# A change to a kernel

A Trainium2 kernel in Tile for eight cores. Each change is traced through the code before it is run; then its result is given, and at the end why.

## The inputs

From the reference program:

~~~python
kernel_name = 'mk_seq_preln_d1_jaxref_r8_8f780b'
~~~

The reference program's inputs, by name, type and shape, before any split over the cores:

~~~text
L0_attn_x: bfloat16 [4, 1024, 128]
L0_attn_ln_w: bfloat16 [128]
L0_attn_ln_b: bfloat16 [128]
L0_attn_wq: bfloat16 [16, 128, 8]
L0_attn_wk: bfloat16 [16, 128, 8]
L0_attn_wv: bfloat16 [16, 128, 8]
L0_attn_wo: bfloat16 [128, 128]
L0_ffn_rw: bfloat16 [8, 128]
L0_ffn_rb: bfloat16 [8]
L0_ffn_w1: bfloat16 [8, 128, 512]
L0_ffn_b1: bfloat16 [8, 512]
L0_ffn_w2: bfloat16 [8, 512, 128]
L0_ffn_b2: bfloat16 [8, 128]
L0_ffn_sw1: bfloat16 [128, 512]
L0_ffn_sb1: bfloat16 [512]
L0_ffn_sw2: bfloat16 [512, 128]
L0_ffn_sb2: bfloat16 [128]
~~~

## The kernel

This version passes the check below.

~~~python
from concourse import mybir, bass
F32 = mybir.dt.float32
BF = mybir.dt.bfloat16
H16 = mybir.dt.float16
U32 = mybir.dt.uint32
I32 = mybir.dt.int32
ACT = mybir.ActivationFunctionType
ALU = mybir.AluOpType
AX = mybir.AxisListType
ET = mybir.EngineType
EPS = 1e-5
CAP = 512.0
SC = 1.0 / (8.0 ** 0.5)
SLO, SHI = 1e-30, 1e30
PAY = 68
def input_shard_spec():
    return {"L0_attn_x": (("core_a", "core_b"), None, None)}
def kernel(tc, ins, outs):
    nc = tc.nc
    pid = nc.partition_id()
    par = pid % 2
    V, G, PE, S = nc.vector, nc.gpsimd, nc.tensor, nc.scalar
    with tc.tile_pool(name="sb", bufs=1) as sb, \
            tc.tile_pool(name="wk", bufs=2) as wk, \
            tc.tile_pool(name="pp", bufs=8) as ppool, \
            tc.tile_pool(name="ps", bufs=1, space=bass.MemoryType.PSUM) as ps:
        xd = ins["L0_attn_x"]
        x_k = sb.tile([128, 8, 128], BF, name="x_k")
        x_o = sb.tile([128, 4, 128], BF, name="x_o")
        x_rows = xd[0]
        x_par = x_rows.rearrange("(t p two) d -> two p t d", two=2, p=128)
        x_blk = x_rows.rearrange("(k p) d -> p k d", p=128)
        nc.sync.dma_start(out=x_k[:, 0:2], in_=x_blk[:, 0:2])
        nc.scalar.dma_start(out=x_k[:, 2:4], in_=x_blk[:, 2:4])
        lnwb = sb.tile([128, 2], BF, name="lnwb")
        nc.sync.dma_start(out=lnwb[:, 0:1], in_=ins["L0_attn_ln_w"][:].rearrange("(p o) -> p o", o=1))
        nc.sync.dma_start(out=lnwb[:, 1:2], in_=ins["L0_attn_ln_b"][:].rearrange("(p o) -> p o", o=1))
        wraw = {}
        for nm, eng in (("q", nc.scalar), ("k", nc.sync), ("v", nc.sync)):
            w = sb.tile([128, 16, 8], BF, name="wraw_" + nm)
            eng.dma_start(out=w[:], in_=ins["L0_attn_w" + nm][:].rearrange("h d e -> d h e"))
            wraw[nm] = w[:].rearrange("p h e -> p (h e)")
        nc.sync.dma_start(out=x_k[:, 4:8], in_=x_blk[:, 4:8])
        nc.sync.dma_start(out=x_o[:], in_=x_par[bass.ds(par, 1)].rearrange("o p t d -> p (o t) d"))
        wo_raw = sb.tile([128, 128], BF, name="wo_raw")
        nc.sync.dma_start(out=wo_raw[:], in_=ins["L0_attn_wo"][:])
        rw_raw = sb.tile([8, 128], BF, name="rw_raw")
        nc.sync.dma_start(out=rw_raw[:], in_=ins["L0_ffn_rw"][:])
        rb_bc = sb.tile([128, 8], BF, name="rb_bc")
        nc.sync.dma_start(out=rb_bc[:], in_=ins["L0_ffn_rb"][:].rearrange("(o e) -> o e", o=1).broadcast_to([128, 8]))
        w1r = sb.tile([128, 9, 512], BF, name="w1r")
        w1l = sb.tile([128, 9, 512], BF, name="w1l")
        b1r = sb.tile([9, 512], BF, name="b1r")
        w2r = sb.tile([128, 9, 4, 128], BF, name="w2r")
        b2blk = sb.tile([128, 4, 128], BF, name="b2blk")
        nc.sync.dma_start(out=w1r[:, 0:8, :], in_=ins["L0_ffn_w1"][:].rearrange("e d f -> d e f"))
        nc.sync.dma_start(out=w1l[:, 0:8, :], in_=ins["L0_ffn_w1"][:, 127:128, :].rearrange("e o f -> o e f").broadcast_to([128, 8, 512]))
        nc.sync.dma_start(out=w1r[:, 8, :], in_=ins["L0_ffn_sw1"][:])
        nc.sync.dma_start(out=w1l[:, 8, :], in_=ins["L0_ffn_sw1"][127:128, :].broadcast_to([128, 512]))
        nc.sync.dma_start(out=b1r[0:8, :], in_=ins["L0_ffn_b1"][:])
        nc.sync.dma_start(out=b1r[8:9, :], in_=ins["L0_ffn_sb1"][:].rearrange("(o f) -> o f", o=1))
        nc.sync.dma_start(out=w2r[:, 0:8], in_=ins["L0_ffn_w2"][:].rearrange("e (c p) d -> p e c d", c=4))
        nc.sync.dma_start(out=w2r[:, 8], in_=ins["L0_ffn_sw2"][:].rearrange("(c p) d -> p c d", c=4))
        G.memset(b2blk[:], 0.0)
        for t in range(4):
            nc.sync.dma_start(out=b2blk[32 * t:32 * t + 8, t, :], in_=ins["L0_ffn_b2"][:])
            nc.sync.dma_start(out=b2blk[32 * t + 8:32 * t + 9, t, :], in_=ins["L0_ffn_sb2"][:].rearrange("(o f) -> o f", o=1))
        mhalf = sb.tile([128, 4], F32, name="mhalf")
        epsb = sb.tile([128, 1], F32, name="epsb")
        sd = sb.tile([128, 2], F32, name="sd")
        dmy = sb.tile([128, 1], F32, name="dmy")
        jmp = sb.tile([128, 128], F32, name="jmp")
        bi = sb.tile([128, 16], F32, name="bi")
        mi = sb.tile([128, 64], F32, name="mi")
        iota8 = sb.tile([128, 8], F32, name="iota8")
        id16 = sb.tile([128, 128], H16, name="id16")
        bml = sb.tile([128, 16], F32, name="bml")
        bm = sb.tile([128, 16], H16, name="bm")
        BM = sb.tile([128, 16, 128], H16, name="BM")
        ln_wb = sb.tile([128, 2], F32, name="ln_wb")
        cm2 = sb.tile([128, 2, 64], BF, name="cm2")
        zz = sb.tile([128, 512], BF, name="zz")
        VA = sb.tile([128, 8, 16, 10], H16, name="VA")
        pz = [sb.tile([128, 16, 128], BF, name="pz%d" % i) for i in range(2)]
        m127 = sb.tile([128, 2], F32, name="m127")
        id32 = sb.tile([128, 128], F32, name="id32")
        strict_m1 = sb.tile([128, 128], BF, name="strict_m1")
        incl_m1 = sb.tile([128, 128], BF, name="incl_m1")
        Mp = sb.tile([128, 4, 32], BF, name="Mp")
        onesb = sb.tile([128, 128], BF, name="onesb")
        smask = sb.tile([128, 8, 16], BF, name="smask")
        idb = sb.tile([128, 128], BF, name="idb")
        cmask = sb.tile([128, 64], BF, name="cmask")
        def consts_a():
            G.iota(bi[:], pattern=[[-8, 16]], base=0, channel_multiplier=1, allow_small_or_imprecise_dtypes=True)
            G.iota(jmp[:], pattern=[[1, 128]], base=0, channel_multiplier=-1, allow_small_or_imprecise_dtypes=True)
            G.iota(mi[:], pattern=[[2, 64]], base=0, channel_multiplier=-1, allow_small_or_imprecise_dtypes=True)
            G.iota(iota8[:], pattern=[[1, 8]], base=0, channel_multiplier=0, allow_small_or_imprecise_dtypes=True)
            V.memset(zz[:], 0.0)
            V.memset(mhalf[:], -0.5)
            V.memset(epsb[:], EPS * EPS / (1.0 + EPS))
            V.memset(VA[:, :, :, 8:9], 1.0)
            V.tensor_single_scalar(bml[:], bi[:], 7.0, op=ALU.is_le)
            V.scalar_tensor_tensor(bm[:], bi[:], 0.0, bml[:], ALU.is_ge, ALU.mult)
            V.tensor_single_scalar(id16[:], jmp[:], 0.0, op=ALU.is_equal)
            V.tensor_copy(BM[:, 0:8], bm[:, 0:8].unsqueeze(2).broadcast_to([128, 8, 128]))
            G.tensor_copy(BM[:, 8:16], bm[:, 8:16].unsqueeze(2).broadcast_to([128, 8, 128]))
        def consts_b():
            V.tensor_single_scalar(cm2[:, 0, :], mi[:], 0.0, op=ALU.is_ge)
            V.tensor_single_scalar(cm2[:, 1, :], mi[:], -1.0, op=ALU.is_ge)
            V.tensor_copy(cmask[:], cm2[:, bass.ds(par, 1), :].rearrange("p o f -> p (o f)"))
            V.tensor_copy(idb[:], id16[:])
        def consts_e():
            V.tensor_single_scalar(m127[:, 1:2], jmp[:, 0:1], -126.5, op=ALU.is_le)
            V.tensor_single_scalar(m127[:, 0:1], jmp[:, 0:1], -126.5, op=ALU.is_ge)
            V.tensor_single_scalar(id32[:], jmp[:], 0.0, op=ALU.is_equal)
        def consts_f():
            G.tensor_scalar(strict_m1[:], jmp[:], 0.0, 1.0, ALU.is_gt, ALU.subtract)
            G.tensor_scalar(incl_m1[:], jmp[:], 0.0, 1.0, ALU.is_ge, ALU.subtract)
            G.memset(onesb[:], 1.0)
            G.memset(Mp[:], 0.0)
            G.memset(smask[:], 1.0)
            G.memset(smask[:, :, 0:1], 0.0)
        KT = sb.tile([128, 1024], H16, name="KT")
        QBD = sb.tile([128, 4, 16, 128], H16, name="QBD")
        zx = sb.tile([128, 4, 128], F32, name="zx")
        x1 = sb.tile([128, 4, 128], F32, name="x1")
        uT = sb.tile([128, 512], H16, name="uT")
        mine = sb.tile([128, PAY], BF, name="mine")
        rwT = sb.tile([128, 8], F32, name="rwT")
        w1c = sb.tile([128, 9, 4, 128], H16, name="w1c")
        prepd = {}
        def go(f, *a):
            for _ in f(*a) or ():
                pass
        def prep_lnA(t, agg=True):
            st = wk.tile([128, 2, 6], F32, name="st")
            mv = wk.tile([128, 2, 2], F32, name="mv")
            for i in range(2):
                V.bn_stats(st[:, i, :], x_k[:, 2 * t + i, :])
            prepd[t] = (st, mv)
            if agg:
                prep_lnA2(t)
        def prep_lnA2(t):
            st, mv = prepd[t]
            for i in range(2):
                V.bn_aggr(mv[:, i, :], st[:, i, :])
            rs = wk.tile([128, 2], F32, name="rs")
            prepd[t] = (mv, rs)
            if t > 1:
                prep_eps(t)
        def prep_eps(t):
            mv = prepd[t][0]
            V.tensor_single_scalar(mv[:, :, 1], mv[:, :, 1], EPS * EPS / (1.0 + EPS), op=ALU.add)
        def prep_sd(t):
            mv, rs = prepd[t]
            S.activation(sd[:], mv[:, :, 1], ACT.Sqrt, bias=epsb[:])
        def prep_rs(t):
            V.reciprocal(prepd[t][1][:], sd[:])
        def prep_pow(t):
            mv, rs = prepd[t]
            G.tensor_tensor(rs[:], mv[:, :, 1], mhalf[:, 0:2], ALU.pow)
        yns = {}
        def prep_lnB(t, eng=None, ii=(0, 1)):
            eng = eng or (V if t < 2 else G)
            mv, rs = prepd[t]
            if 0 in ii:
                yns[t] = wk.tile([128, 2, 128], H16, name="yn")
            for i in ii:
                eng.tensor_scalar(yns[t][:, i], x_k[:, 2 * t + i, :], mv[:, i, 0:1], rs[:, i:i + 1], ALU.subtract, ALU.mult)
        def prep_trP(t, tag="misc"):
            yn = yns.pop(t)
            tp = ps.tile([128, 2, 128], H16, name="tp", tag="misc") if tag == "misc" else \
                ps.tile([128, 2, 512], F32, name="sc", tag="sc", bufs=3)[:, 0, 0:128].bitcast(H16).rearrange("p (a b) -> p a b", a=2)
            for i in range(2):
                PE.transpose(tp[:, i, :], yn[:, i], id16[:])
            prepd[t] = tp
        def prep_trV(t):
            tp = prepd[t]
            yT = wk.tile([128, 2, 128], H16, name="yT")
            V.tensor_scalar(yT[:], tp[:], ln_wb[:, 0:1], ln_wb[:, 1:2], ALU.mult, ALU.add)
            prepd[t] = yT
        def prep_tr(t):
            prep_trP(t)
            yield
            prep_trV(t)
        def prep_q(t):
            prep_qP(t)
            yield
            prep_qV(t)
        def prep_qP(t):
            qp = ps.tile([128, 256], F32, name="qp", tag="misc")
            PE.matmul(qp[:], lhsT=wraw["q"], rhs=prepd[t][:].rearrange("p a b -> p (a b)"), start=True, stop=True)
            qts[t] = qp
        def prep_qV(t):
            qp = qts[t]
            QT = wk.tile([128, 128], H16, name="QT")
            V.tensor_copy(QT[:], qp[:].rearrange("p (i two) -> p two i", two=2)[:, bass.ds(par, 1), :].rearrange("p o i -> p (o i)"))
            qts[t] = QT
        def prep_k(t):
            kp = ps.tile([128, 256], F32, name="kp", tag="acc" if t == 0 else "misc")
            PE.matmul(kp[:], lhsT=wraw["k"], rhs=prepd[t][:].rearrange("p a b -> p (a b)"), start=True, stop=True)
            yield
            (S.copy if t == 0 else V.tensor_copy)(KT[:, t * 256:(t + 1) * 256], kp[:])
        qts = {}
        def qbd(t, h0, h1, eng=V):
            eng.tensor_tensor(QBD[:, t, h0:h1, :], qts[t][:].unsqueeze(1).broadcast_to([128, h1 - h0, 128]), BM[:, h0:h1, :], ALU.mult)
        def prep_v(t):
            yT = prepd[t]
            vp = ps.tile([128, 2, 128], F32, name="vp", tag="acc" if t == 0 else "misc")
            for j in range(2):
                PE.matmul(vp[:, j, :], lhsT=yT[:, j, :], rhs=wraw["v"], start=True, stop=True)
            yield
            V.tensor_copy(VA[:, 2 * t:2 * t + 2, :, 0:8], vp[:].rearrange("p j (h e) -> p j h e", e=8))
        ownd = {}
        def own_st(t):
            st = wk.tile([128, 2, 6], F32, name="st4")
            mv = sb.tile([128, 2, 2], F32, name="mv4_%d" % t)
            for i in range(2):
                V.bn_stats(st[:, i, :], x_o[:, t + i, :])
            for i in range(2):
                V.bn_aggr(mv[:, i, :], st[:, i, :])
            V.tensor_single_scalar(mv[:, :, 1], mv[:, :, 1], EPS, op=ALU.add)
            rs = sb.tile([128, 2], F32, name="rs4_%d" % t)
            G.tensor_tensor(rs[:], mv[:, :, 1], mhalf[:, 0:2], ALU.pow)
            for i in range(2):
                ownd[t + i] = (mv[:, i, 0:1], rs[:, i:i + 1])
        def own_zx(t):
            mu, rs = ownd[t]
            zt = wk.tile([128, 128], F32, name="zt")
            G.tensor_scalar(zt[:], x_o[:, t, :], mu, rs, ALU.subtract, ALU.mult)
            G.tensor_tensor(zx[:, t, :], zt[:], x_o[:, t, :], ALU.add)
        def rw_prep():
            rp = ps.tile([128, 8], BF, name="rp", tag="misc")
            PE.transpose(rp[:], rw_raw[:], idb[0:8, 0:8])
            yield
            V.tensor_copy(rwT[:], rp[:])
        b1h = sb.tile([9, 512], H16, name="b1h")
        def w1_prep(e):
            V.tensor_tensor(w1c[:, e].rearrange("p c f -> p (c f)"), w1r[:, e, :], w1l[:, e, :], ALU.subtract)
            if e == 0:
                G.tensor_copy(b1h[:], b1r[:])
            if e == 8:
                nc.sync.dma_start(out=w1c[127:128].rearrange("p e c f -> p e (c f)"), in_=b1h[:])
        units = []
        for t in range(4):
            diag = [(t, 2 * t, 0, False), (t, 2 * t, 1, False), (t, 2 * t + 1, 0, True)]
            old = [(t, kb, hg, False) for kb in range(2 * t) for hg in range(2)]
            units += old[:8] + diag + old[8:]
        def scores(u):
            t, kb, hg, half = u
            sc = ps.tile([128, 2, 512], F32, name="sc", tag="sc", bufs=3)
            for b_ in range(2):
                if half:
                    rhs = QBD[:, t, 8 * b_:8 * b_ + 8, 64:128]
                    o = sc[:, b_, :].rearrange("p (h q) -> p h q", q=64)
                else:
                    h0 = 8 * hg + 4 * b_
                    rhs = QBD[:, t, h0:h0 + 4, :]
                    o = sc[:, b_, :].rearrange("p (h q) -> p h q", q=128)
                PE.matmul(o, lhsT=KT[:, kb * 128:(kb + 1) * 128], rhs=rhs, start=True, stop=True)
            return sc
        def expo(u, sc):
            t, kb, hg, half = u
            p = ppool.tile([128, 1024], BF, name="p")
            S.activation(p[:], sc[:].rearrange("p a b -> p (a b)"), ACT.Exp, scale=SC)
            return p
        def mask(u, p):
            t, kb, hg, half = u
            if half:
                pv = p[:].rearrange("p (h q) -> p h q", q=64)
                V.tensor_tensor(pz[t % 2][:, :, 64:128], pv, cmask[:].unsqueeze(1).broadcast_to([128, 16, 64]), ALU.mult)
                return pz[t % 2]
            if kb == 2 * t:
                pv = p[:].rearrange("p (h q) -> p h q", q=128)
                (V if t > 0 or hg else G).tensor_tensor(pv[:, :, 0:64], pv[:, :, 0:64], cmask[:].unsqueeze(1).broadcast_to([128, 8, 64]), ALU.mult)
            return p
        acc = {}
        def av(u, p):
            t, kb, hg, half = u
            if "a" not in acc:
                acc["a"] = ps.tile([128, 2, 16, 16], F32, name="acc", tag="acc")
            a = acc["a"]
            if t not in acc:
                acc[t] = True
                PE.matmul(a[:, t % 2].rearrange("p a b -> p (a b)"), lhsT=zz[:, 0:128], rhs=zz[:, 0:256], start=True, stop=False, skip_group_check=True)
            if half:
                for h in range(16):
                    PE.matmul(a[:, t % 2, h, 0:9], lhsT=p[:, h, :], rhs=VA[:, kb, h, 0:9], start=False, stop=False, skip_group_check=True)
            else:
                for k in range(8):
                    h = 8 * hg + k
                    PE.matmul(a[:, t % 2, h, 0:9], lhsT=p[:, k * 128:(k + 1) * 128], rhs=VA[:, kb, h, 0:9], start=False, stop=False, skip_group_check=True)
        pd = {}
        def post0a(t):
            aS = wk.tile([128, 16, 9], F32, name="aS")
            V.tensor_copy(aS[:], acc["a"][:, t % 2, :, 0:9])
            pd[t] = aS
        def post0(t):
            rec = wk.tile([128, 16], F32, name="rec")
            at = wk.tile([128, 16, 8], H16, name="at")
            src = pd[t] if t < 3 else acc["a"][:, t % 2]
            V.reciprocal(rec[:], src[:, :, 8])
            V.tensor_tensor(at[:], src[:, :, 0:8], rec[:].unsqueeze(2).broadcast_to([128, 16, 8]), ALU.mult)
            pd[t] = at
            aSd[t] = rec
        aSd = {}
        def guard(t):
            rec = aSd[t]
            okl = wk.tile([128, 16], F32, name="okl")
            V.tensor_single_scalar(okl[:], rec[:], SLO, op=ALU.is_ge)
            ok = wk.tile([128, 16], F32, name="ok")
            V.scalar_tensor_tensor(ok[:], rec[:], SHI, okl[:], ALU.is_le, ALU.mult)
            with nc.allow_low_precision("counts up to 16 are exact in bf16"):
                V.tensor_reduce(mine[:, 64 + t:65 + t], ok[:], AX.X, ALU.add)
        def post1(t):
            at = pd[t]
            atp = ps.tile([128, 128], H16, name="atp", tag="misc")
            PE.transpose(atp[:], at[:].rearrange("p h e -> p (h e)"), id16[:])
            yield
            aT = wk.tile([128, 128], H16, name="aT")
            V.tensor_copy(aT[:], atp[:])
            pd[t] = aT
        def post2(t):
            aT = pd[t]
            op = ps.tile([128, 128], F32, name="op", tag="misc")
            PE.matmul(op[:], lhsT=aT[:], rhs=wo_raw[:], start=True, stop=True)
            yield
            V.tensor_tensor(x1[:, t, :], op[:], zx[:, t, :], ALU.add)
            st = wk.tile([128, 6], F32, name="st2")
            V.bn_stats(st[:], x1[:, t, :])
            mv = wk.tile([128, 2], F32, name="mv2")
            V.bn_aggr(mv[:], st[:])
            rs = wk.tile([128, 1], F32, name="rs2")
            V.tensor_single_scalar(mv[:, 1:2], mv[:, 1:2], EPS, op=ALU.add)
            G.tensor_tensor(rs[:], mv[:, 1:2], mhalf[:, 0:1], ALU.pow)
            pd[t] = (mv, rs)
        def post2b(t):
            mv, rs = pd[t]
            u = wk.tile([128, 128], F32, name="u")
            V.tensor_scalar(u[:], x1[:, t, :], mv[:, 0:1], rs[:], ALU.subtract, ALU.mult)
            pd[t] = u
        def post3(t):
            u = pd[t]
            up = ps.tile([128, 128], F32, name="up", tag="misc")
            PE.transpose(up[:], u[:], id32[:])
            yield
            u32 = wk.tile([128, 128], F32, name="u32")
            V.tensor_copy(u32[:], up[:])
            pd[t] = u32
        def post4(t):
            u32 = pd[t]
            lg = ps.tile([128, 8], F32, name="lg", tag="misc")
            PE.matmul(lg[:], lhsT=u32[:], rhs=rwT[:], start=True, stop=False)
            PE.matmul(lg[:], lhsT=id16[:], rhs=rb_bc[:], start=False, stop=True)
            yield
            mx = wk.tile([128, 8], F32, name="mx")
            V.max(mx[:], lg[:])
            ix = wk.tile([128, 8], U32, name="ix")
            V.max_index(ix[:], mx[:], lg[:])
            V.tensor_tensor(mine[:, 0:64].rearrange("p (s t e) -> p s t e", s=2, t=4)[:, :, t, :], iota8[:].unsqueeze(1).broadcast_to([128, 2, 8]),
                            ix[:, 0:2].unsqueeze(2).broadcast_to([128, 2, 8]), ALU.is_equal)
        def post5(t):
            V.tensor_scalar(uT[:, t * 128:(t + 1) * 128], pd[t][:], m127[:, 0:1], m127[:, 1:2], ALU.mult, ALU.add)
        with tc.manual_schedule():
            consts_a()
            wps = ps.tile([128, 2, 512], F32, name="wps", tag="sc", bufs=3)
            def warm(k, n=512):
                for _ in range(k):
                    PE.matmul(wps[:, 0, 0:n], lhsT=zz[:, 0:128], rhs=zz[:, 0:n], start=True, stop=True)
            warm(8)
            warm(1, 64)
            prep_lnA(0)
            prep_sd(0)
            prep_lnA(1, False)
            prep_rs(0)
            prep_lnA2(1)
            S.activation(dmy[:], mhalf[:, 0:1], ACT.Exp)
            S.copy(pz[1][:, :, 0:64], zz[:, 0:64].unsqueeze(1).broadcast_to([128, 16, 64]))
            prep_lnB(0)
            prep_eps(1)
            prep_pow(1)
            prep_trP(0)
            V.tensor_scalar(ln_wb[:, 0:1], lnwb[:, 0:1], (1.0 + EPS) ** -0.5, None, ALU.mult)
            V.tensor_copy(ln_wb[:, 1:2], lnwb[:, 1:2])
            prep_trV(0)
            prep_qP(0)
            go(prep_k, 0)
            prep_lnB(1, V, (0,))
            prep_lnB(1, G, (1,))
            prep_qV(0)
            qbd(0, 12, 16, G)
            qbd(0, 0, 4)
            prep_trP(1, "sc")
            qbd(0, 4, 8)
            warm(1)
            scs = {0: scores(units[0])}
            qbd(0, 8, 12)
            prep_trV(1)
            scs[1] = scores(units[1])
            prep_qP(1)
            consts_b()
            prep_qV(1)
            G.memset(pz[0][:, :, 0:64], 0.0)
            side = {}
            def at_iter(n, f, *a):
                side.setdefault(n, []).append((f, a))
            sched = [
                (0, qbd, 1, 0, 8), (0, qbd, 1, 8, 16), (0, prep_v, 0), (0, prep_k, 1),
                (1, prep_lnA, 2), (1, prep_pow, 2),
                (2, prep_v, 1), (2, prep_lnB, 2, G, (0,)),
                (3, prep_lnB, 2, V, (1,)), (3, own_st, 0), (3, own_zx, 0),
                (5, prep_tr, 2),
                (6, post0a, 0), (6, prep_q, 2),
                (7, qbd, 2, 0, 8), (7, qbd, 2, 8, 16), (7, rw_prep),
                (8, post0, 0),
                (9, post1, 0), (9, prep_lnA, 3), (9, prep_pow, 3),
                (10, prep_lnB, 3, G, (0,)),
                (11, post2, 0), (11, consts_e), (11, prep_lnB, 3, V, (1,)),
                (12, prep_tr, 3), (12, own_zx, 1),
                (13, post0a, 1), (13, prep_k, 2), (13, post2b, 0),
                (14, own_st, 2), (14, post3, 0), (14, consts_f),
                (15, post0, 1), (15, prep_q, 3),
                (16, qbd, 3, 0, 8), (16, post4, 0), (16, own_zx, 2),
                (17, qbd, 3, 8, 16), (17, post1, 1), (17, post5, 0),
                (18, prep_v, 2),
                (19, post2, 1), (19, own_zx, 3),
                (21, post2b, 1), (21, post3, 1),
                (22, post4, 1),
                (23, post5, 1), (23, prep_k, 3), (23, w1_prep, 0), (23, guard, 0),
                (24, post0a, 2), (24, w1_prep, 1),
                (25, post0, 2), (25, w1_prep, 2),
                (26, post1, 2), (26, w1_prep, 3),
                (27, post2, 2), (27, w1_prep, 4), (27, w1_prep, 5),
                (28, w1_prep, 6), (28, w1_prep, 7), (28, prep_v, 3),
                (29, w1_prep, 8),
                (30, post2b, 2), (30, post3, 2),
                (31, guard, 1),
                (32, post4, 2), (32, guard, 2),
                (33, post5, 2),
            ]
            for it in sched:
                at_iter(it[0], it[1], *it[2:])
            hsd = {}
            hps = {}
            def hA_mm(e, cp):
                sc = ps.tile([128, 2, 512], F32, name="sc", tag="sc", bufs=3)
                for c in range(2):
                    PE.matmul(sc[:, c, 0:384], lhsT=w1c[:, e, 2 * cp + c, :], rhs=uT[:, 0:384], start=True, stop=True)
                hps[e, cp] = sc
            def hA_act(e, cp):
                if e not in hsd:
                    hsd[e] = wk.tile([128, 4, 384], BF, name="hs", bufs=5)
                S.activation(hsd[e][:, 2 * cp:2 * cp + 2, :], hps.pop((e, cp))[:, :, 0:384], ACT.Gelu)
            N = len(units)
            LAG = 3
            ps_ = {}
            nav = 0
            pend = []
            for n, u in enumerate(units):
                p = expo(u, scs.pop(n))
                if n + 2 < N:
                    scs[n + 2] = scores(units[n + 2])
                for g in pend:
                    next(g, None)
                gens = [f(*a) for f, a in side.get(n, [])]
                pend = [g for g in gens if g is not None]
                if any(f is prep_q for f, a in side.get(n, [])):
                    for g in pend:
                        next(g)
                ps_[n] = (u, mask(u, p))
                if n >= N - 2:
                    hA_mm(0, n - N + 2)
                for _ in range(2):
                    lag = min(LAG, max(1, N - n))
                    if nav in (3, 10, 21):
                        lag += 1
                    if nav <= n - lag:
                        av(*ps_.pop(nav))
                        nav += 1
                if not any(f is prep_q for f, a in side.get(n, [])):
                    for g in pend:
                        next(g)
            for n in range(nav, N):
                av(*ps_.pop(n))
            M = sb.tile([128, 4, 9], F32, name="M")
            ysb = {}
            def ffn_hA(e, cps=(0, 1)):
                for cp in cps:
                    hA_mm(e, cp)
                    hA_act(e, cp)
            yps = {}
            def ymm(e, ks=(0, 1, 2)):
                hs = hsd[e]
                if ks[0] == 0:
                    yps[e] = ps.tile([128, 3, 128], F32, name="y", tag="acc" if e in (0, 1, 3, 5, 7) else "misc")
                y = yps[e]
                for k in ks:
                    for c in range(4):
                        PE.matmul(y[:, k, :], lhsT=hs[:, c, k * 128:(k + 1) * 128], rhs=w2r[:, e, c, :], start=(c == 0), stop=(c == 3))
                if ks[-1] == 2:
                    hsd.pop(e)
            def yev(e):
                yy = sb.tile([128, 3, 128], BF, name="ysb%d" % e)
                V.tensor_copy(yy[:], yps.pop(e)[:])
                ysb[e] = yy
            def bias():
                V.tensor_copy(Mp[:, :, 0:9], M[:])
                sc = ps.tile([128, 2, 512], F32, name="sc", tag="sc", bufs=3)
                mt = sc[:, 0, :].bitcast(BF)[:, 0:128]
                PE.transpose(mt, Mp[:].rearrange("p t e -> p (t e)"), idb[:])
                MT = wk.tile([128, 128], BF, name="MT", bufs=1)
                V.tensor_copy(MT[:], mt)
                yield
                PE.matmul(sc[:, 1, :], lhsT=MT[:], rhs=b2blk[:].rearrange("p t d -> p (t d)"), start=True, stop=True)
                yield
                V.tensor_tensor(x1[:].rearrange("p t d -> p (t d)"), x1[:].rearrange("p t d -> p (t d)"), sc[:, 1, :], ALU.add)
            def comb01(e):
                nv = 2 if e < 3 else 1
                for t in range(nv):
                    V.scalar_tensor_tensor(x1[:, t, :], ysb[e][:, t, :], M[:, t, e:e + 1], x1[:, t, :], ALU.mult, ALU.add)
            xg = sb.tile([128, 2, 128], F32, name="xg")
            def combG(e, t, first=False):
                mb = M[:, t, e:e + 1].broadcast_to([128, 128])
                if first:
                    G.tensor_tensor(xg[:, t - 1, :], ysb[e][:, t, :], mb, ALU.mult)
                else:
                    xt = wk.tile([128, 128], F32, name="xt")
                    G.tensor_tensor(xt[:], ysb[e][:, t, :], mb, ALU.mult)
                    G.tensor_tensor(xg[:, t - 1, :], xg[:, t - 1, :], xt[:], ALU.add)
            def addG(t):
                G.tensor_tensor(x1[:, t, :], x1[:, t, :], xg[:, t - 1, :], ALU.add)
            ys = sb.tile([128, 5, 128], F32, name="ys")
            Mi = M[:].bitcast(U32)
            def combY(e):
                y = yps.pop(e)
                V.copy_predicated(ys[:, 0:3, :], Mi[:, 0:3, e:e + 1].broadcast_to([128, 3, 128]), y[:])
            every = sb.tile([128, 8, PAY], BF, name="every")
            al = [sb.tile([128, 8, 128], BF, name="all%d" % t) for t in range(4)]
            ccd = {}
            def exchange():
                cc = ccd["cc"]
                inc = cc.remote_dma_broadcast_einops(every[:], mine[:], remote_sem=cc.sems[4], repeat="R p f -> S p R f")
                cc.wait_inc(cc.sems[4], inc, acquire=[every[:]])
            odst = outs[0][:].rearrange("b (t p h) d -> t p b (h d)", t=4, h=2)
            outt = [sb.tile([128, 128], BF, name="out%d" % t) for t in range(4)]
            def send(t):
                cc = ccd["cc"]
                V.tensor_tensor(outt[t][:], x1[:, t, :], ys[:, t, :], ALU.add)
                for g, (p0, p1) in enumerate(((0, 128),) if t < 3 else ((0, 64), (64, 128))):
                    sem = cc.sems[t] if g == 0 else cc.sems[5]
                    inc = cc.remote_dma_broadcast_einops(al[t][p0:p1], outt[t][p0:p1], remote_sem=sem, repeat="R p f -> S p R f")
                    cc.wait_inc(sem, inc, acquire=[al[t][p0:p1]])
                    nc.sync.dma_start(out=odst[t][p0:p1], in_=al[t][p0:p1].rearrange("p (b h) d -> p b (h d)", h=2))
            evh = every[:].rearrange("p (b h) f -> p b h f", h=2)
            def Eh(k, h):
                return evh[:, :, h, 32 * k:32 * k + 32]
            E1 = every[:, :, 0:32]
            E2 = every[:, :, 32:64]
            rt = {}
            def te(x):
                return x.rearrange("p b (t e) -> p b t e", e=8)
            def prefix_a(A0, A1, key):
                s1 = wk.tile([128, 8, 16], BF, name="s1")
                V.tensor_tensor(s1[:].rearrange("p e (b t) -> p b t e", t=4), te(A0), te(A1), ALU.add)
                inc_ = wk.tile([128, 8, 16], BF, name="inc_")
                V.tensor_tensor_scan(inc_[:].rearrange("p e b -> p (e b)"), smask[:].rearrange("p e b -> p (e b)"),
                                     s1[:].rearrange("p e b -> p (e b)"), 0.0, ALU.mult, ALU.add)
                rt["s" + key] = (A0, A1, s1, inc_)
            def prefix_b(key, total):
                A0, A1, s1, inc_ = rt["s" + key]
                P = ps.tile([128, 2, 512], F32, name="P" + key, tag="sc", bufs=3)[:, 0, 0:264].rearrange("p (s e) -> p s e", e=8)
                Pv = P[:, 0:32, :].rearrange("p (b h t) e -> p h b t e", b=4, h=2)
                s1v = s1[:].rearrange("p e (b t) -> p b t e", t=4)
                incv = inc_[:].rearrange("p e (b t) -> p b t e", t=4)
                def mm(out, lhsT, rhs, st):
                    PE.matmul(out, lhsT=lhsT, rhs=rhs, start=st, stop=False, skip_group_check=True)
                mm(Pv[:, 0], strict_m1[:], s1v, True)
                mm(Pv[:, 0], onesb[:], incv, False)
                mm(Pv[:, 1], onesb[:], incv, True)
                mm(Pv[:, 1], strict_m1[:], te(A1), False)
                mm(Pv[:, 1], incl_m1[:], te(A0), False)
                if total:
                    mm(P[:, 32, :], onesb[:], inc_[:, :, 15], True)
                rt["P" + key] = P
            def route1b():
                P1 = rt["P1"]
                ovE = wk.tile([128, 8, 32], BF, name="ovE")
                V.scalar_tensor_tensor(ovE[:], P1[:, 0:32, :].rearrange("p (r t) e -> p r (t e)", t=4), CAP, E1, ALU.is_ge, ALU.mult)
                ovf = sb.tile([128, 32], BF, name="ovf")
                with nc.allow_low_precision("sums of one-hots"):
                    V.tensor_reduce(ovf[:], ovE[:].rearrange("p r (t e) -> p (r t) e", e=8), AX.X, ALU.add)
                E2m = sb.tile([128, 8, 32], BF, name="E2m")
                V.tensor_tensor(te(E2m[:]), te(E2), ovf[:].rearrange("p (r t) -> p r t", t=4).unsqueeze(3).broadcast_to([128, 8, 4, 8]), ALU.mult)
                E2h = E2m[:].rearrange("p (b h) f -> p b h f", h=2)
                prefix_a(E2h[:, :, 0], E2h[:, :, 1], "2")
                used = sb.tile([128, 8], F32, name="used")
                V.tensor_single_scalar(used[:], P1[:, 32, :], CAP, op=ALU.min)
                kp = sb.tile([128, 4, 8], F32, name="kp")
                V.tensor_tensor(kp[:].rearrange("p t e -> p (t e)"), E1[:, bass.ds(pid, 1)].rearrange("p o f -> p (o f)"),
                                ovE[:, bass.ds(pid, 1)].rearrange("p o f -> p (o f)"), ALU.subtract)
                rt.update(ovf=ovf, used=used, E2m=E2m, kp=kp)
            def route2b():
                ovf, used, E2m, kp, P2 = rt["ovf"], rt["used"], rt["E2m"], rt["kp"], rt["P2"]
                ow = bass.ds(pid * 4, 4)
                e2o = E2m[:, bass.ds(pid, 1)].rearrange("p o (t e) -> p (o t) e", e=8)
                pu = wk.tile([128, 4, 8], F32, name="pu")
                V.tensor_tensor(pu[:], P2[:, ow, :], used[:].unsqueeze(1).broadcast_to([128, 4, 8]), ALU.add)
                V.tensor_tensor(pu[:], pu[:], e2o, ALU.mult)
                val = wk.tile([128, 4], F32, name="val")
                V.tensor_reduce(val[:], pu[:], AX.X, ALU.add)
                tk = wk.tile([128, 4], F32, name="tk")
                V.tensor_single_scalar(tk[:], val[:], CAP, op=ALU.is_lt)
                V.scalar_tensor_tensor(M[:, :, 8], val[:], CAP, ovf[:, ow], ALU.is_ge, ALU.mult)
                m2 = wk.tile([128, 4, 8], F32, name="m2")
                V.tensor_tensor(m2[:], e2o, tk[:].unsqueeze(2).broadcast_to([128, 4, 8]), ALU.mult)
                V.tensor_tensor(M[:, :, 0:8], m2[:], kp[:], ALU.add)
            hB = {}
            def ffn_hB(e):
                ne = min(2, 9 - e)
                sc = ps.tile([128, 2, 512], F32, name="sc", tag="sc", bufs=3)
                for k in range(ne):
                    for c in range(4):
                        PE.matmul(sc[:, k, c * 128:(c + 1) * 128], lhsT=w1c[:, e + k, c, :], rhs=uT[:, 384:512], start=True, stop=True)
                hs = wk.tile([128, 2, 4, 128], BF, name="hsB", bufs=5)
                S.activation(hs[:, 0:ne].rearrange("p a c f -> p a (c f)"), sc[:, 0:ne, :], ACT.Gelu)
                hB[e] = hs
            ypB = {}
            def ymmB(e, tag):
                ne = min(2, 9 - e)
                if tag == "sc":
                    y = ps.tile([128, 2, 512], F32, name="sc", tag="sc", bufs=3)[:, 0, 0:256].rearrange("p (k d) -> p k d", k=2)
                else:
                    y = ps.tile([128, 2, 128], F32, name="yB", tag=tag)
                hs = hB.pop(e)
                for k in range(ne):
                    for c in range(4):
                        PE.matmul(y[:, k, :], lhsT=hs[:, k, c, :], rhs=w2r[:, e + k, c, :], start=(c == 0), stop=(c == 3))
                ypB[e] = y
            def combB(e):
                ne = min(2, 9 - e)
                V.copy_predicated(ys[:, 3:3 + ne, :], Mi[:, 3, e:e + ne].unsqueeze(2).broadcast_to([128, ne, 128]), ypB.pop(e)[:, 0:ne, :])
            flag = sb.tile([1, 1], I32, name="flag")
            def unsafe_a():
                cnt = wk.tile([128, 1], F32, name="cnt")
                V.tensor_reduce(cnt[:], every[:, :, 64:68], AX.XY, ALU.add)
                bad = wk.tile([128, 1], BF, name="bad")
                V.tensor_single_scalar(bad[:], cnt[:], 511.5, op=ALU.is_lt)
                rt["bad"] = bad
            def unsafe_b():
                PE.matmul(rt["P2"][:, 32, 0:1], lhsT=onesb[:], rhs=rt["bad"][:], start=True, stop=True, skip_group_check=True)
            def tail(slow):
                with tc.collective(replica_groups=[list(range(8))], shared_outs=[every[:]] + [a[:] for a in al], sems=6) as cc:
                    ccd["cc"] = cc
                    if slow:
                        hA_mm(0, 0)
                        hA_mm(0, 1)
                    hA_act(0, 0)
                    hA_act(0, 1)
                    ffn_hA(1, (0,))
                    G.memset(ys[:], 0.0)
                    if not slow:
                        post0(3)
                    go(post1, 3)
                    go(post2, 3)
                    ffn_hA(1, (1,))
                    ffn_hA(2, (0,))
                    ymm(0)
                    ffn_hA(2, (1,))
                    if not slow:
                        guard(3)
                    post2b(3)
                    yev(0)
                    go(post3, 3)
                    ffn_hA(3, (0,))
                    ymm(1, (0,))
                    go(post4, 3)
                    exchange()
                    post5(3)
                    ffn_hA(3, (1,))
                    ymm(1, (1, 2))
                    yev(1)
                    ffn_hA(4)
                    ymm(2)
                    prefix_a(Eh(0, 0), Eh(0, 1), "1")
                    unsafe_a()
                    yev(2)
                    prefix_b("1", True)
                    ffn_hA(5)
                    ymm(3)
                    ffn_hA(6, (0,))
                    route1b()
                    yev(3)
                    ymm(4)
                    prefix_b("2", False)
                    unsafe_b()
                    ffn_hA(6, (1,))
                    route2b()
                    if not slow:
                        V.tensor_copy(flag[:], rt["P2"][0:1, 32, 0:1])
                    yev(4)
                    for e in range(5):
                        combG(e, 2, e == 0)
                    combG(3, 1, True)
                    combG(4, 1)
                    ffn_hA(7, (0,))
                    ymm(5)
                    ffn_hA(7, (1,))
                    combY(5)
                    bg = bias()
                    ffn_hA(8)
                    next(bg)
                    comb01(0)
                    ymm(6)
                    combY(6)
                    next(bg)
                    ffn_hB(0)
                    comb01(1)
                    ffn_hB(2)
                    ymm(7)
                    next(bg, None)
                    combY(7)
                    ffn_hB(4)
                    ymm(8)
                    comb01(2)
                    addG(2)
                    addG(1)
                    ffn_hB(6)
                    comb01(3)
                    combY(8)
                    ymmB(0, "acc")
                    ffn_hB(8)
                    comb01(4)
                    send(1)
                    send(0)
                    ymmB(2, "misc")
                    combB(0)
                    send(2)
                    ymmB(4, "acc")
                    combB(2)
                    ymmB(6, "sc")
                    ymmB(8, "sc")
                    combB(4)
                    combB(6)
                    V.tensor_tensor(x1[:, 3, :], x1[:, 3, :], ys[:, 4, :], ALU.add)
                    combB(8)
                    send(3)
            tail(False)
        n_unsafe = nc.values_load(flag[0:1, 0:1], min_val=0, max_val=128)
        with tc.If(n_unsafe > 0):
            ng2 = sb.tile([128, 2, 256], BF, name="ng2")
            qi = sb.tile([128, 256], F32, name="qi")
            G.iota(qi[:], pattern=[[1, 256]], base=0, channel_multiplier=-2, allow_small_or_imprecise_dtypes=True)
            V.tensor_scalar(ng2[:, 0, :], qi[:], 0.0, -1e30, ALU.is_gt, ALU.mult)
            V.tensor_scalar(ng2[:, 1, :], qi[:], 1.0, -1e30, ALU.is_gt, ALU.mult)
            ngq = sb.tile([128, 256], BF, name="ngq")
            V.tensor_copy(ngq[:], ng2[:, bass.ds(par, 1), :].rearrange("p o f -> p (o f)"))
            for t in range(4):
                nk = 2 * t + 2
                at = wk.tile([128, 16, 8], H16, name="at")
                for h in range(16):
                    sc = ps.tile([128, 2, 512], F32, name="sc", tag="sc", bufs=3)
                    for c in range((nk + 3) // 4):
                        w = min(512, nk * 128 - 512 * c)
                        PE.matmul(sc[:, c, 0:w], lhsT=QBD[:, t, h, :], rhs=KT[:, 512 * c:512 * c + w], start=True, stop=True)
                    scf = sc[:].rearrange("p a b -> p (a b)")
                    sS = wk.tile([128, 1024], F32, name="sS", bufs=1)
                    if t > 0:
                        V.tensor_copy(sS[:, 0:256 * t], scf[:, 0:256 * t])
                    V.tensor_tensor(sS[:, 256 * t:256 * t + 256], scf[:, 256 * t:256 * t + 256], ngq[:], ALU.add)
                    nm = wk.tile([128, 1], F32, name="nm")
                    V.tensor_reduce(nm[:], sS[:, 0:nk * 128], AX.X, ALU.max)
                    V.tensor_single_scalar(nm[:], nm[:], -SC, op=ALU.mult)
                    p = ppool.tile([128, 1024], BF, name="p")
                    S.activation(p[:, 0:nk * 128], sS[:, 0:nk * 128], ACT.Exp, bias=nm[:], scale=SC)
                    a = ps.tile([128, 16], F32, name="accs", tag="acc")
                    for kb in range(nk):
                        tp = ps.tile([128, 128], BF, name="tps", tag="misc")
                        PE.transpose(tp[:], p[:, kb * 128:(kb + 1) * 128], idb[:])
                        pT = wk.tile([128, 128], BF, name="pT")
                        V.tensor_copy(pT[:], tp[:])
                        PE.matmul(a[:, 0:9], lhsT=pT[:], rhs=VA[:, kb, h, 0:9], start=(kb == 0), stop=(kb == nk - 1))
                    rc = wk.tile([128, 1], F32, name="rc")
                    V.reciprocal(rc[:], a[:, 8:9])
                    V.tensor_scalar(at[:, h, :], a[:, 0:8], rc[:], None, ALU.mult)
                pd[t] = at
                if t < 3:
                    for f in (post1, post2, post2b, post3, post4, post5):
                        go(f, t)
            tail(True)
~~~

## The check

Each version is built for the chip and then run in the instruction-level simulator with its race detector on. The run must end, and the outputs must be finite and agree with the reference within bounds. A version can fail by a data race, a semaphore race, a deadlock, NaN or inf, wrong values, a read of memory that it has not written, or a refusal by the build. The simulator fills memory that was never written with NaN and refuses most reads of bytes that still belong to an earlier tile. Tile gives a tile its slot at its first write; tiles of one tag take their slots in the order in which the code first writes them, while other ready work may be reordered; a deadlock over slots is found when the kernel is built. The race detector takes semaphore waits and drains, with what follows from them, as order. Queue order serves between TensorE's matmuls and transposes, except in the row-tile case below; on another engine it does not order a compute instruction's write after an earlier compute instruction's read, whatever the distance. It also counts as data races, when nothing orders them, two engines on one PSUM bank and 32-partition quadrant, reads included; two matmuls from different row tiles of one tiling mode into one bank and quadrant; and two Pool instructions in which different Q7 cores both read or both write the same 16 partitions, the cores being counted from each operand's start partition. A wait on an engine's compute instruction covers its earlier compute instructions. Most reads of SBUF or PSUM bytes last written under another tensor's name are refused, padding included.

## Change 1, to the kernel above

~~~diff
--- before.py
+++ after.py
@@ -297,7 +297,7 @@
             V.tensor_copy(aS[:], acc["a"][:, t % 2, :, 0:9])
             pd[t] = aS
         def post0(t):
-            rec = wk.tile([128, 16], F32, name="rec")
+            rec = wk.tile([128, 16], F32, name="rec", bufs=4)
             at = wk.tile([128, 16, 8], H16, name="at")
             src = pd[t] if t < 3 else acc["a"][:, t % 2]
             V.reciprocal(rec[:], src[:, :, 8])
@@ -425,18 +425,18 @@
                 (17, qbd, 3, 8, 16), (17, post1, 1), (17, post5, 0),
                 (18, prep_v, 2),
                 (19, post2, 1), (19, own_zx, 3),
-                (21, post2b, 1), (21, post3, 1),
-                (22, post4, 1),
-                (23, post5, 1), (23, prep_k, 3), (23, w1_prep, 0), (23, guard, 0),
-                (24, post0a, 2), (24, w1_prep, 1),
-                (25, post0, 2), (25, w1_prep, 2),
-                (26, post1, 2), (26, w1_prep, 3),
-                (27, post2, 2), (27, w1_prep, 4), (27, w1_prep, 5),
+                (21, post2b, 1),
+                (22, post3, 1), (22, w1_prep, 0),
+                (23, post4, 1), (23, w1_prep, 1),
+                (24, post0a, 2), (24, prep_k, 3), (24, post5, 1), (24, w1_prep, 2),
+                (25, post0, 2), (25, w1_prep, 3), (25, guard, 0),
+                (26, post1, 2), (26, w1_prep, 4), (26, w1_prep, 5),
+                (27, post2, 2), (27, guard, 1),
                 (28, w1_prep, 6), (28, w1_prep, 7), (28, prep_v, 3),
                 (29, w1_prep, 8),
-                (30, post2b, 2), (30, post3, 2),
-                (31, guard, 1),
-                (32, post4, 2), (32, guard, 2),
+                (30, post2b, 2), (30, guard, 2),
+                (31, post3, 2),
+                (32, post4, 2),
                 (33, post5, 2),
             ]
             for it in sched:
~~~

### Trace

1. The hunks, in order.
 - `post0`: `rec` in pool `wk` gets `bufs=4` where the pool default was 2. Tag "rec" is [128,16] F32, 64 bytes per partition per slot.
 - `sched`, t=1: `post3` moves 21→22, `post4` 22→23, `post5` 23→24. These touch PSUM tag "misc", `wk` tags `u`, `u32`, `mx`, `ix`, plus `mine` and `uT[:,128:256]`.
 - `sched`, `prep_k(3)` moves 23→24: "misc", `KT[:,768:1024]`.
 - `w1_prep(0..5)` move about one iteration earlier: `w1c`, `b1h`.
 - `guard`: 0 moves 23→25 (after `post0(2)`), 1 moves 31→27, 2 moves 32→30.
 - t=2: `post3` moves 30→31; `post4` stays at 32 and `post5` at 33.

2. Are all calls still present? The old list between 21 and 33 holds post2b/3/4/5 of 1, prep_k 3, w1_prep 0 to 8, guard 0 to 2, post0a/0/1/2/2b/3/4/5 of 2 and prep_v 3. The new list has each of them once. Nothing is dropped or doubled.

3. How an iteration runs. `for g in pend: next(g, None)` first finishes last iteration's generators. Then `gens = [f(*a) ...]` runs plain functions at once and only creates generators. After the `av` calls `next(g)` runs their first halves (earlier only where `prep_q` is listed, at 6 and 15, both outside the hunk). So a generator at n writes PSUM late in n and is read at the start of n+1.

4. Can the single "misc" slot (`bufs=1`) deadlock? That needs two misc generators in one iteration, so that the second writes before the first is read. New misc generators are: 22 post3(1), 23 post4(1), 24 prep_k(3), 25 none, 26 post1(2), 27 post2(2), 28 prep_v(3), 31 post3(2), 32 post4(2). There is one per iteration. At 24, `lg` of post4(1) is read by `V.max` and `V.max_index` at the top, and `kp` is written later. At 23, `up` of post3(1) is copied before `lg` is written. The slot passes on in code order.

5. Does the `pd[1]` chain hold? post2(1) at 19 ends at 20 with `pd[t] = (mv, rs)`. post2b(1) at 21 stores `u`. post3(1) starts at 22 and reads `u`; its second half at the top of 23 sets `pd[1] = u32`. post4(1) starts late in 23 and reads `u32`. post5(1) runs at 24 and reads `pd[t][:]`, still `u32`, because post4 does not assign `pd`. The shapes are unchanged.

6. The `pd[2]` chain. post2(2) starts at 27 and ends at 28; post2b(2) at 30 makes `u`; post3(2) runs late in 31 and sets `u32` at the top of 32; post4(2) runs late in 32 and finishes at 33; post5(2) runs at 33. The units count 3+7+11+15 = 36, so `hA_mm(0, ...)` comes at n = 34 and 35 and reads `uT[:, 0:384]`, whose three parts were written at 17, 24 and 33. No generator is left pending past 35.

7. Tags `u` and `u32` have two slots. `u32(0)` was last read at 17 by post5(0), `u32(1)` at 24, and `u32(2)` is first written at 32. `u(0)` was read at 14, `u(1)` at 22, and `u(2)` is written at 30. No writer precedes the last reader of its slot's earlier tile.

8. The guard move is the sharpest point. Could `rec` of t=2 need the slot of `rec(0)` while guard(0) still has to read it? At 25 the list order is `post0, 2`, then `w1_prep, 3`, then `guard, 0`. `V.reciprocal(rec[:], ...)` of t=2 precedes guard(0) on the vector queue. With two slots, rec(0) and rec(1) would hold both and the third write would wait for a reader behind it. With `bufs=4`, rec(0) at 8, rec(1) at 15, rec(2) at 25 and rec(3) in `tail(False)` take four distinct slots. `post0` runs four times in all: `tail(True)` skips it by `if not slow`, and the If block uses `rc`, another tag. No reuse ever happens, so this cycle cannot form.

9. Does each guard read a written `rec`? `aSd[t] = rec` is set at 8, 15 and 25, and the guards run at 25, 27 and 30. guard(3) in the tail follows post0(3). `okl` and `ok` have two slots; each is consumed inside its own guard. Each guard writes `mine[:, 64 + t:65 + t]`, and all four columns are written before `exchange()`, which reads `mine[:]`. The `allow_low_precision` block is untouched.

10. Is `prep_k(3)` at 24 early enough? t=3 begins at unit 21: 21 to 28 are kb 0 to 3, 29 to 31 are the diagonal kb 6 and 7, and 32 to 35 are kb 4 and 5. `scores(units[29])` is issued at n=27. `V.tensor_copy` into `KT[:, 768:1024]` runs at the top of 25. `prepd[3]` is `yT` from the top of 13 and must last until prep_v(3) at 28; it is the last `yT` allocated, so nothing claims its slot.

11. The weight preparation. w1_prep(0) at 22 also writes `b1h`. At 29 w1_prep(8) issues the DMA of `b1h` into `w1c[127:128]`, after w1_prep 6 and 7 at 28 and its own subtraction, so row 127 is overwritten last as before. All inputs are DMA tiles issued at the start; Tile puts the waits. The first read of `w1c` is at 34.

12. Does vector work moving between iterations break PSUM rules? The moved PSUM accesses are `up`, `lg` and `kp`, all in misc and written by TensorE then read by VectorE. The Trainium skill's PSUM page warns that two engines in one bank and quadrant collide even on disjoint columns; tile dependencies order write before read, and the one-slot tag orders the read before the next write. guard touches only SBUF, which leaves `acc` with the readers it had.

13. Space. Two more `rec` slots add 128 bytes per partition before padding. The large tiles (QBD 16 KiB, ppool 16 KiB, `hs` 15 KiB, `hsB` 10 KiB, four FFN arrays of 9 KiB and the rest) come to roughly 155 to 165 KiB, against about 208 KiB usable on the Trainium skill's SBUF page. There is ample distance.

14. Weighing. The riskiest new access is guard(0)'s late read of `rec(0)` after the write of `rec(2)`; `name="rec", bufs=4` closes it. Every other move keeps producer before consumer and one misc generator per iteration. The values computed are the same. The forecast is a pass.

Verdict before the run: it passes the check (chance of passing: 95 in 100).

### Result

The version passed the check.

## Why change 1 passed

A near version deadlocked:

~~~text
concourse.bass_interp.DeadlockException: Deadlock detected!
Tile rec_804 (needed by I-806, InstReciprocal from kernel.py::303) is waiting for a slot of tag 'rec' (without tag= or offset=, a tile's tag is its name) of pool 'wk' (bufs=2); all of that tag's slots are held by rec_435, rec_604.
If the tiles on a line above must be live at the same time, raise bufs= for their tag or give some of them another tag.
Core 0, ins I-807, InstTensorTensor from kernel.py::304 deadlocked waiting for instruction I-806, InstReciprocal from kernel.py::303 to complete in instruction I-807
[cut]
~~~

From that version to this one:

~~~diff
--- before.py
+++ after.py
@@ -298,5 +298,5 @@
             pd[t] = aS
         def post0(t):
-            rec = wk.tile([128, 16], F32, name="rec")
+            rec = wk.tile([128, 16], F32, name="rec", bufs=4)
             at = wk.tile([128, 16, 8], H16, name="at")
             src = pd[t] if t < 3 else acc["a"][:, t % 2]
~~~

The place where this could most easily have broken is the third `rec`. The change moves `guard, 0` from iteration 23 to 25, where the list reads `(25, post0, 2), (25, w1_prep, 3), (25, guard, 0)`. `post0` and `guard` hold no `yield`, so they emit in that order: `V.reciprocal(rec[:], ...)` of t=2 comes before `V.tensor_single_scalar(okl[:], rec[:], SLO, ...)` of t=0. At that reciprocal rec(0) and rec(1) both still await their guards.

With the pool's default of two slots the third first write waits for a release that depends on a reader placed behind it in the scheduled vector order. The near version, which differs only by lacking `bufs=4`, shows this: rec_804, needed by the `InstReciprocal`, waits for tag 'rec' of pool 'wk' (bufs=2), both slots held by rec_435 and rec_604.

`rec = wk.tile([128, 16], F32, name="rec", bufs=4)` gives each of the four `post0` calls its own slot; `tail(True)` skips `post0(3)`. The rule, a tile takes its slot at its first write and a tag's slots are limited, is the check's and the message's. Before the change `guard, 0` stood at 23, ahead of the reciprocal at 25, so rec(0) was free by then.

On a chip. No chip run of this version is shown, and a pass in the simulator leaves that open.

The trace in hindsight. The forecast was right, and step 8 decided it: it found the exact cycle that the near version's message reports and closed it with `bufs=4`. Steps 4, 5, 6 and 10 recount correctly: at most one misc generator per listed iteration (25 has none), 36 units, `scores(units[29])` issued at n=27.

Step 9 holds for both tails: in `tail(True)` guard(3) is skipped by `if not slow` and guards 0 to 2 are not rerun, but the four columns keep the first pass's values, which were written before either `exchange()`. Step 13's total is an estimate, not a sum; growth is 128 bytes before padding. The pass settles the doubts over misc slots, the later `KT` write and the moved guards in the simulator only.

To carry over. When a reader of a rotating tile is moved later in a manual schedule, count how many tiles of its tag first written before that reader must be live at the same time, and compare with the tag's `bufs`.
